# A change to a kernel

A Trainium2 kernel in raw Bass. Each change is traced through the code before it is run; then its result is given, and at the end why.

## The inputs

The reference program's inputs, by name, type and shape:

~~~text
x: float32 [64, 64, 256]
ctx_2048: float32 [64, 64, 256]
mask_1xSxS2_ff0: float32 [1, 64, 64]
L0_attn_W_in: float32 [256, 1288]
L0_attn_conv_w: float32 [768, 4]
L0_attn_conv_b: float32 [768]
L0_attn_dt_bias: float32 [8]
L0_attn_A_log: float32 [8]
L0_attn_D_param: float32 [8]
L0_attn_norm_w: float32 [512]
L0_attn_W_out: float32 [512, 256]
L0_xattn_Wq: float32 [256, 2048]
L0_xattn_bq: float32 [2048]
L0_xattn_Wk: float32 [256, 512]
L0_xattn_bk: float32 [512]
L0_xattn_Wv: float32 [256, 512]
L0_xattn_bv: float32 [512]
L0_xattn_Wo: float32 [2048, 256]
L0_xattn_qn_w: float32 [128]
L0_xattn_kn_w: float32 [128]
L0_ffn_w_gate: float32 [1024, 256]
L0_ffn_w_up: float32 [1024, 256]
L0_ffn_w_down: float32 [256, 1024]
L0_ffn_ln_weight: float32 [1024]
~~~

## The kernel

This version passes the check below. Parts that the changes do not touch are left out, as marked.

~~~python
from contextlib import ExitStack
import numpy as np
import concourse.bass as bass
from concourse import mybir
F32 = mybir.dt.float32
BF16 = mybir.dt.bfloat16
F32R = mybir.dt.float32r
ACT = mybir.ActivationFunctionType
ALU = mybir.AluOpType
AX = mybir.AxisListType
P = 128
SEQ = 64
D = 256
DC = D // P
PKW = 32
NG = P // PKW
DI = 512
NHM = 8
HP = DI // NHM
NCH = (DI + 2 * P) // P
XCH = DI // P
TAPS = 4
LN_EPS = 1e-5
NH, NKV, HD = 16, 4, 128
NPAIR = NH // 2
RMS_EPS = 1e-6
FF = 1024
FC = FF // P
QMAX = 127.0
QUANT_EPS = 1e-5
ROUND = 1.5 * 2.0 ** 23
ATANH = (0.33333320, 0.20003780, 0.14118310, 0.13425749)
LOG = 10
class Step:
    def __init__(self, sem, rate, k):
        self.sem, self.rate, self.k = sem, rate, k
def after(eng, step, tiles):
    if not isinstance(tiles, int) or tiles > 0:
        eng.wait_ge(step.sem, tiles * step.rate - (step.rate - step.k - 1))
def count(eng, step, value):
    if not isinstance(value, int) or value > 0:
        eng.wait_ge(step.sem, value)
def bcast(ap, shape):
    return ap.to_broadcast(shape)
def decoder_layer(nc, x, ctx_2048, mask, W_in, conv_w, conv_b, dt_bias, A_log, D_param, norm_w, W_out,
                  Wq, bq, Wk, bk, Wv, bv, Wo, qn_w, kn_w, w_gate, w_up, w_down, ln_weight, out):
    B = x.shape[0]
    TILES = B * SEQ // P
# ... lines 49 to 51 left out
    with ExitStack() as ctx:
        def sb(name, shape, dt=F32):
            return ctx.enter_context(nc.sbuf_tensor(name, shape, dt))
        def sem(name):
            return ctx.enter_context(nc.semaphore(name))
# ... lines 57 to 66 left out
        nw = sb("nw", [P, XCH])
        dtb = sb("dtb", [P, NHM])
        a_neg = sb("a_neg", [P, NHM])
        d_ch = sb("d_ch", [P, XCH])
        wq = sb("wq", [P, DC, NH * HD])
        wk_hi = sb("wk_hi", [P, DC, NKV * HD], F32R)
# ... lines 73 to 91 left out
        x1 = sb("x1", [P, D])
        m_st = sb("m_st", [P, 6])
        m_mv = sb("m_mv", [P, 4])
        m_xn = sb("m_xn", [P, D])
        m_xnT = sb("m_xnT", [P, DC, P])
        xc = sb("xc", [P, NCH, P])
        th = sb("th", [P, NCH, P])
        dts = sb("dts", [P, 12, NHM])
        later_r = sb("later_r", [P, P], F32R)
        dtA_hi = sb("dtA_hi", [P, NHM], F32R)
        dtA_lo = sb("dtA_lo", [P, NHM])
        seg_hi = sb("seg_hi", [P, NHM, SEQ], F32R)
        seg_lo = sb("seg_lo", [P, NHM, SEQ], F32R)
        decay = sb("decay", [P, NHM, SEQ])
        gm = sb("gm", [P, SEQ])
        mbd = sb("mbd", [P, NHM, P])
        xdt = sb("xdt", [P, NHM, HP])
        yT = sb("yT", [P, XCH, P])
        zs = sb("zs", [P, XCH, P])
        m_sq = sb("m_sq", [P, XCH, P])
        ssy = sb("ssy", [P, 3])
        c_in = sb("c_in", [P, D])
        x_x = sb("x_x", [P, D])
        x2 = sb("x2", [P, D])
        x_st = sb("x_st", [P, 6])
        x_mv = sb("x_mv", [P, 4])
        x_xn = sb("x_xn", [P, D])
        xcT = sb("xcT", [P, 2 * DC, P])
        c_hi = sb("c_hi", [P, DC, P], F32R)
        c_lo = sb("c_lo", [P, DC, P], F32R)
        kb = sb("kb", [P, NKV, HD])
# ... lines 123 to 148 left out
        h_sq = sb("h_sq", [P, FF])
        wv = h_sq[:].rearrange("p (c n) -> p c n", c=DC)
        w_stage = [qT[:].rearrange("p a h s -> p (a h s)"), q2[:].rearrange("p a h s -> p (a h s)"),
                   oT[:].rearrange("p h a s -> p (h a s)")]
        w_tern = [hl[:].bitcast(BF16), h[:].bitcast(BF16), hl[:].bitcast(BF16)]
        h_qb = sb("h_qb", [P, FF], BF16)
        h_qT = sb("h_qT", [P, FC, P], BF16)
        bank = [ctx.enter_context(nc.psum_tensor(f"bank{n}", [P, 512], F32)) for n in range(8)]
        M0, M1, M2, X0, X1, X2, F0, F1 = bank
        names = """p_waited v_waited g_waited sp_waited a_waited x_loaded c_loaded out_stored
          w_in_l w_conv w_skip w_out_l w_small w_q_l w_attn w_kv w_gate_l w_up_l w_down_l
          c_memset c_ident c_select c_later c_consts p_exp p_scaled p_wout p_qk p_hi p_lo
          q_sum q_tot q_step q_bf q_t q_evac
          xm_loaded m_stats+m_mean m_veps+m_rstd m_xn m_T m_xnT m_X2+m_Z+m_X1 m_tapb+m_tapa
          m_raw+m_rl+m_nabs m_u m_up+m_rec+m_ratio m_log m_dt+m_dtA m_dAh+m_dAl m_Rh+m_Rl m_seg m_E m_tz m_zs
          m_tap m_convb+m_conva m_tb+m_ta m_bc+m_xs m_G m_Gm+m_Ma m_Xtr m_Xdt
          m_Y m_y+m_yf m_sq m_ssy m_v4+m_ry m_out m_x1
          x_copy x_stats+x_mean x_veps+x_rstd x_xn x_T x_TT x_K+x_V x_kb+x_vb x_ksq x_kss x_kv+x_rk+x_kh
          x_chi+x_clo x_KT x_kT x_Q0+x_Q1+x_Q2+x_Q3 x_qb1 x_qb0+x_qb2+x_qb3 x_sq0+x_sq1+x_sq2+x_sq3 x_ss x_ssc x_ssT x_qv x_rq
          x_S0+x_S1 x_scaled0+x_scaled1 x_masked0+x_masked1 x_mx0+x_mx1 x_less0+x_less1 x_ex0+x_ex1
          x_sum0+x_inv0+x_sum1+x_inv1 x_p0+x_p1 x_PT0+x_PT1 x_pT0+x_pT1 x_O0+x_O1
          x_oT00+x_oT01+x_oT10+x_oT11 x_out x_x2
          f_copy f_stats+f_mean f_veps+f_rstd f_xn f_am+f_am2+f_r+f_s f_q1+f_q2 f_T f_qTc
          f_G0+f_U0+f_G1+f_U1 f_t0+f_t1 f_g0+f_h0+f_g1+f_h1 f_ss f_hl f_amh f_cs
          f_su+f_c+f_cc+f_css+f_var+f_rr+f_crr f_max+f_inv+f_dq+f_qs f_hq1+f_hq2 f_HT f_hT f_out f_x3""".split()
        s = {}
        for group in names:
            parts = group.split("+")
            shared = sem(group.replace("+", "_"))
            for k, part in enumerate(parts):
                s[part] = Step(shared, len(parts), k)
        x_Q = [s["x_Q0"], s["x_Q1"], s["x_Q2"], s["x_Q3"]]
        x_qb = [s["x_qb0"], s["x_qb1"], s["x_qb2"], s["x_qb3"]]
        x_q2 = [s["x_sq0"], s["x_sq1"], s["x_sq2"], s["x_sq3"]]
        x_S, x_s1, x_s2 = [s["x_S0"], s["x_S1"]], [s["x_scaled0"], s["x_scaled1"]], [s["x_masked0"], s["x_masked1"]]
        x_mx, x_s4, x_ex = [s["x_mx0"], s["x_mx1"]], [s["x_less0"], s["x_less1"]], [s["x_ex0"], s["x_ex1"]]
        x_sum, x_inv, x_p = [s["x_sum0"], s["x_sum1"]], [s["x_inv0"], s["x_inv1"]], [s["x_p0"], s["x_p1"]]
        x_PT, x_pT = [s["x_PT0"], s["x_PT1"]], [s["x_pT0"], s["x_pT1"]]
        x_O = [s["x_O0"], s["x_O1"]]
        x_oT = [[s["x_oT00"], s["x_oT01"]], [s["x_oT10"], s["x_oT11"]]]
        x_PTbank = [X1, F1]
        x_Obank = [[X2, X1], [X0, F1]]
        x_Qbank = [X0, X1, X2, X0]
        W_CONV, W_SKIP, W_SMALL, W_ATTN = 4, 3, 6, 3
        block = ctx.enter_context(nc.Block())
        def tiles(i):
            return [i + 2 - k if 0 <= i + 2 - k < TILES else None for k in range(7)]
        @block.sync
        def _(sp):
            def row(v, n):
                return v.rearrange("(o n) -> o n", o=1).to_broadcast([P, n])
            sp.dma_start(x_in[:], x_t[0]).then_inc(s["x_loaded"].sem, 16)
            sp.dma_start(w_in[:], W_in.rearrange("(c p) n -> p c n", p=P)).then_inc(s["w_in_l"].sem, 16)
            sp.dma_start(cw[:], conv_w.rearrange("(j p) w -> p j w", p=P)).then_inc(s["w_conv"].sem, 16)
            sp.dma_start(a_neg[:], row(A_log, NHM)).then_inc(s["w_conv"].sem, 16)
            sp.dma_start(dtb[:], row(dt_bias, NHM)).then_inc(s["w_conv"].sem, 16)
            sp.dma_start(cb[:], conv_b.rearrange("(j p) -> p j", p=P), allow_slow_non_contiguous=True).then_inc(s["w_conv"].sem, 16)
            for u in range(2):
                sp.dma_start(d_ch[u * HP:(u + 1) * HP, :],
                             D_param.rearrange("(j u) -> u j", u=2)[u:u + 1].to_broadcast([HP, XCH]),
                             allow_slow_non_contiguous=True).then_inc(s["w_skip"].sem, 16)
            sp.dma_start(nw[:], norm_w.rearrange("(j p) -> p j", p=P), allow_slow_non_contiguous=True).then_inc(s["w_skip"].sem, 16)
            sp.dma_start(w_out[:], W_out.rearrange("(j p) n -> p j n", p=P)).then_inc(s["w_out_l"].sem, 16)
            sp.dma_start(c_in[:], ctx_t[0]).then_inc(s["c_loaded"].sem, 16)
            def load_x(t):
                after(sp, s["m_xn"], t)
                sp.sem_inc(s["sp_waited"].sem, 1)
                count(sp, s["x_loaded"], t * 16)
                sp.sem_inc(s["sp_waited"].sem, 1)
                sp.dma_start(x_in[:], x_t[t]).then_inc(s["x_loaded"].sem, 16)
            def load_xm(t):
                after(sp, s["m_x1"], t)
                sp.sem_inc(s["sp_waited"].sem, 1)
                count(sp, s["xm_loaded"], t * 16)
                sp.sem_inc(s["sp_waited"].sem, 1)
                sp.dma_start(x_m[:], x_t[t]).then_inc(s["xm_loaded"].sem, 16)
            def load_ctx(t):
                after(sp, s["x_T"], t)
                sp.sem_inc(s["sp_waited"].sem, 1)
                count(sp, s["c_loaded"], t * 16)
                sp.sem_inc(s["sp_waited"].sem, 1)
                sp.dma_start(c_in[:], ctx_t[t]).then_inc(s["c_loaded"].sem, 16)
            def store(t):
                after(sp, s["f_x3"], t + 1)
                sp.sem_inc(s["sp_waited"].sem, 1)
                count(sp, s["out_stored"], t * 16)
                sp.sem_inc(s["sp_waited"].sem, 1)
                sp.dma_start(out_t[t], x3[:]).then_inc(s["out_stored"].sem, 16)
            def body(i):
                if not isinstance(i, int) or i + 2 < TILES:
                    load_x(i + 2)
                if not isinstance(i, int) or i < TILES:
                    load_xm(i)
                if not isinstance(i, int) or 0 < i < TILES:
                    load_ctx(i)
                if not isinstance(i, int) or i > 3:
                    store(i - 4)
# ... lines 246 to 249 left out
            sp.dma_start(wq[:], Wq.rearrange("(c p) n -> p c n", p=P)).then_inc(s["w_q_l"].sem, 16)
            sp.dma_start(bqT[:], bq.rearrange("(h p) -> p h", p=P), allow_slow_non_contiguous=True).then_inc(s["w_small"].sem, 16)
            sp.dma_start(qk_w[:, 0:1], qn_w.rearrange("(p o) -> p o", o=1)).then_inc(s["w_small"].sem, 16)
            sp.dma_start(qk_w[:, 1:2], kn_w.rearrange("(p o) -> p o", o=1)).then_inc(s["w_small"].sem, 16)
# ... lines 254 to 258 left out
            sp.dma_start(wo[:], Wo.rearrange("(h p) n -> p h n", p=P)).then_inc(s["w_attn"].sem, 16)
            for i in range(1, 5):
                body(i)
            with sp.Fori(5, TILES - 2) as i:
                body(i)
            for i in range(TILES - 2, TILES + 4):
                body(i)
            sp.wait_ge(s["out_stored"].sem, 16 * TILES)
        @block.gpsimd
        def _(pool):
            g = nc.gpsimd
            g.memset(ident[:], 0.0).then_inc(s["c_memset"].sem, 1)
            g.memset(ones[:], 1.0).then_inc(s["c_memset"].sem, 1)
            g.memset(minus_half[:], -0.5).then_inc(s["c_memset"].sem, 1)
            g.memset(pick[:], 0.0).then_inc(s["c_memset"].sem, 1)
            g.memset(mbd[:], 0.0).then_inc(s["c_memset"].sem, 1)
            pool.wait_ge(s["c_memset"].sem, 5)
            g.affine_select(out=ident[:], in_=ident[:], compare_op=ALU.not_equal, fill=1.0, base=0,
                            pattern=[[-1, P]], channel_multiplier=1).then_inc(s["c_ident"].sem, 1)
            g.affine_select(out=pick[:], in_=pick[:], compare_op=ALU.not_equal, fill=1.0, base=0,
                            pattern=[[1, 3], [-1, PKW]], channel_multiplier=0).then_inc(s["c_ident"].sem, 1)
            g.affine_select(out=later[:], in_=ones[:], compare_op=ALU.is_ge, fill=0.0,
                            base=-1, pattern=[[-1, P]], channel_multiplier=1).then_inc(s["c_select"].sem, 1)
            g.affine_select(out=upper[:], in_=ones[:], compare_op=ALU.is_ge, fill=0.0,
                            base=0, pattern=[[1, P]], channel_multiplier=-1).then_inc(s["c_select"].sem, 1)
            pool.wait_ge(s["c_ident"].sem, 2)
            g.tensor_copy(identb[:], ident[:]).then_inc(s["c_ident"].sem, 1)
            pool.wait_ge(s["c_ident"].sem, 3)
            pool.wait_ge(s["c_select"].sem, 5)
            g.memset(f_c[:], 0.0).then_inc(s["c_consts"].sem, 1)
            pool.wait_ge(s["w_conv"].sem, 16 * W_CONV)
            g.tensor_scalar(cw[:], cw[:], 0.5, None, ALU.mult).then_inc(s["p_scaled"].sem, 1)
# ... lines 291 to 293 left out
            def ready(step, tiles):
                after(pool, step, tiles)
                pool.sem_inc(s["g_waited"].sem, 1)
            def inv_sqrt(t, variance, veps, done, mv, eps):
                ready(variance, t + 1)
                g.tensor_scalar(mv[:, 2:3], mv[:, 1:2], eps, None, ALU.add).then_inc(veps.sem, 1)
                after(pool, veps, t + 1)
                g.tensor_tensor(mv[:, 3:4], mv[:, 2:3], minus_half[:, 0:1], ALU.pow).then_inc(done.sem, 1)
            def m_norm(t):
                inv_sqrt(t, s["m_mean"], s["m_veps"], s["m_rstd"], m_mv, LN_EPS)
            def m_dt_log(t):
                r, z = dts[:, 5, :], dts[:, 6, :]
                lo, hi, z2, r2 = dts[:, 7, :], dts[:, 10, :], dts[:, 3, :], dts[:, 4, :]
                ready(s["m_ratio"], t + 1)
                g.tensor_tensor(z, r, r, ALU.mult).then_inc(s["m_log"].sem, 1)
                count(pool, s["m_log"], t * LOG + 1)
                g.tensor_tensor(z2, z, z, ALU.mult).then_inc(s["m_log"].sem, 1)
                g.tensor_scalar(lo, z, ATANH[1], ATANH[0], ALU.mult, ALU.add).then_inc(s["m_log"].sem, 1)
                g.tensor_scalar(hi, z, ATANH[3], ATANH[2], ALU.mult, ALU.add).then_inc(s["m_log"].sem, 1)
                g.tensor_tensor(r2, r, r, ALU.add).then_inc(s["m_log"].sem, 1)
                count(pool, s["m_log"], t * LOG + 5)
                g.tensor_tensor(hi, hi, z2, ALU.mult).then_inc(s["m_log"].sem, 1)
                count(pool, s["m_log"], t * LOG + 6)
                g.tensor_tensor(lo, lo, hi, ALU.add).then_inc(s["m_log"].sem, 1)
                count(pool, s["m_log"], t * LOG + 7)
                g.tensor_tensor(lo, lo, z, ALU.mult).then_inc(s["m_log"].sem, 1)
                count(pool, s["m_log"], t * LOG + 8)
                g.tensor_tensor(lo, lo, r2, ALU.mult).then_inc(s["m_log"].sem, 1)
                count(pool, s["m_log"], t * LOG + 9)
                g.tensor_tensor(lo, lo, r2, ALU.add).then_inc(s["m_log"].sem, 1)
                count(pool, s["m_log"], t * LOG + 10)
                after(pool, s["m_rl"], t + 1)
                g.tensor_tensor(dts[:, 11, :], lo, dts[:, 8, :], ALU.add).then_inc(s["m_dt"].sem, 1)
                after(pool, s["m_dt"], t + 1)
                g.tensor_tensor(dts[:, 9, :], dts[:, 11, :], a_neg[:], ALU.mult).then_inc(s["m_dtA"].sem, 1)
                after(pool, s["m_Rl"], t)
                g.tensor_tensor(dtA_hi[:], dts[:, 11, :], a_neg[:], ALU.mult).then_inc(s["m_dAh"].sem, 1)
                after(pool, s["m_dtA"], t + 1)
                after(pool, s["m_dAh"], t + 1)
                g.tensor_tensor(dtA_lo[:], dts[:, 9, :], dtA_hi[:].bitcast(F32), ALU.subtract).then_inc(s["m_dAl"].sem, 1)
            def m_decay_in(t):
                after(pool, s["m_dAl"], t + 1)
                after(pool, s["m_seg"], t)
                g.tensor_tensor(seg_hi[:], bcast(causal[:, :].unsqueeze(1), [P, NHM, SEQ]),
                                bcast(dtA_hi[:].bitcast(F32).unsqueeze(2), [P, NHM, SEQ]), ALU.mult).then_inc(s["m_Rh"].sem, 1)
                g.tensor_tensor(seg_lo[:], bcast(causal[:, :].unsqueeze(1), [P, NHM, SEQ]),
                                bcast(dtA_lo[:].unsqueeze(2), [P, NHM, SEQ]), ALU.mult).then_inc(s["m_Rl"].sem, 1)
            def m_rms(t):
                ready(s["m_ssy"], t + 1)
                g.tensor_scalar(ssy[:, 1:2], ssy[:, 0:1], 1.0 / DI, 4.0 * LN_EPS, ALU.mult, ALU.add).then_inc(s["m_v4"].sem, 1)
                after(pool, s["m_v4"], t + 1)
                g.tensor_tensor(ssy[:, 2:3], ssy[:, 1:2], minus_half[:, 0:1], ALU.pow).then_inc(s["m_ry"].sem, 1)
            def x_norm(t):
                inv_sqrt(t, s["x_mean"], s["x_veps"], s["x_rstd"], x_mv, LN_EPS)
            def x_khat(t):
                ready(s["x_kss"], t + 1)
                g.tensor_scalar(kss[:, 1, :], kss[:, 0, :], 1.0 / HD, RMS_EPS, ALU.mult, ALU.add).then_inc(s["x_kv"].sem, 1)
                after(pool, s["x_kv"], t + 1)
                g.tensor_tensor(kss[:, 2, :], kss[:, 1, :], minus_half[:, 0:NKV], ALU.pow).then_inc(s["x_rk"].sem, 1)
                after(pool, s["x_rk"], t + 1)
                g.tensor_tensor(kb[:], kb[:], bcast(kss[:, 2, :].unsqueeze(2), [P, NKV, HD]),
                                ALU.mult).then_inc(s["x_kh"].sem, 1)
            def x_rms(t):
                after(pool, s["x_qv"], t + 1)
                g.tensor_tensor(rq[:, 1, :], rq[:, 0, :], minus_half[:, :], ALU.pow).then_inc(s["x_rq"].sem, 1)
            def x_split(t):
                after(pool, s["x_TT"], t + 1)
                ready(s["x_V"], t)
                g.tensor_copy(c_hi[:], xcT[:, DC:, :]).then_inc(s["x_chi"].sem, 1)
                after(pool, s["x_chi"], t + 1)
                g.tensor_tensor(c_lo[:], xcT[:, DC:, :], c_hi[:].bitcast(F32), ALU.subtract).then_inc(s["x_clo"].sem, 1)
            def x_mask(t, n):
                after(pool, x_s1[1], t + 1)
                g.tensor_tensor(pr_half[n], pr_half[n], bcast(mask2[:, :].unsqueeze(1), [P, NPAIR, SEQ]),
                                ALU.add).then_inc(x_s2[n].sem, 1)
            def x_sub(t, n):
                after(pool, x_mx[n], t + 1)
                g.tensor_tensor(pr_half[n], pr_half[n], bcast(mx[:, n, 0, :].unsqueeze(2), [P, NPAIR, SEQ]),
                                ALU.subtract).then_inc(x_s4[n].sem, 1)
            def x_prob(t, n):
                after(pool, x_inv[n], t + 1)
                g.tensor_tensor(pr_half[n], pr_half[n], bcast(mx[:, n, 2, :].unsqueeze(2), [P, NPAIR, SEQ]),
                                ALU.mult).then_inc(x_p[n].sem, 1)
            def f_norm(t):
                inv_sqrt(t, s["f_mean"], s["f_veps"], s["f_rstd"], f_mv, LN_EPS)
            def f_scales(t):
                ready(s["f_am2"], t + 1)
                g.tensor_scalar(f_sc[:, 5:6], f_c[:, 0:1], f_sc[:, 1:2], None, ALU.mult).then_inc(s["f_cs"].sem, 1)
                g.tensor_scalar(f_sc[:, 6:7], f_c[:, 1:2], f_sc[:, 1:2], None, ALU.mult).then_inc(s["f_su"].sem, 1)
                after(pool, s["f_cs"], t + 1)
                after(pool, s["f_su"], t + 1)
                g.tensor_tensor(f_sc[:, 7:8], f_sc[:, 5:6], f_sc[:, 6:7], ALU.mult).then_inc(s["f_c"].sem, 1)
# ... lines 386 to 397 left out
            def body(ms, mn, m, xa, xb, f, fb, first=None):
                if m is not None:
                    m_decay_in(m)
                if xa is not None:
                    x_norm(xa)
                if xb is not None:
                    x_mask(xb, 0)
                    x_mask(xb, 1)
                    x_sub(xb, 0)
                    x_sub(xb, 1)
                if f is not None:
                    f_norm(f)
                if xa is not None:
                    x_split(xa)
                if xb is not None:
                    x_prob(xb, 0)
                    x_prob(xb, 1)
                if first == 1:
                    pool.wait_ge(s["p_hi"].sem, 1)
                    g.tensor_tensor(wk_lo[:], wk, wk_hi[:].bitcast(F32), ALU.subtract).then_inc(s["p_lo"].sem, 1)
                    pool.wait_ge(s["p_hi"].sem, 2)
                    g.tensor_tensor(wv_lo[:], wv, wv_hi[:].bitcast(F32), ALU.subtract).then_inc(s["p_lo"].sem, 1)
                if f is not None:
                    f_scales(f)
                if ms is not None:
                    m_norm(ms)
                if m is not None:
                    m_rms(m)
                if xa is not None:
                    x_rms(xa)
                    x_khat(xa)
                if f is not None:
                    f_rms(f)
                if mn is not None:
                    m_dt_log(mn)
            m_norm(0)
            body(*tiles(-1))
            pool.wait_ge(s["w_out_l"].sem, 16)
            pool.wait_ge(s["w_skip"].sem, 16 * W_SKIP)
            g.tensor_tensor(w_out[:], w_out[:], bcast(nw[:, :].unsqueeze(2), [P, XCH, D]),
                            ALU.mult).then_inc(s["p_wout"].sem, 1)
            body(*tiles(0))
            pool.wait_ge(s["w_small"].sem, 16 * W_SMALL)
            g.tensor_tensor(qk_w[:, 2:3], qk_w[:, 0:1], qk_w[:, 1:2], ALU.mult).then_inc(s["p_qk"].sem, 1)
            pool.wait_ge(s["p_qk"].sem, 1)
            g.tensor_scalar(qk_w[:, 2:3], qk_w[:, 2:3], float(HD) ** -0.5, None, ALU.mult).then_inc(s["p_qk"].sem, 1)
            body(*tiles(1), first=1)
            pool.wait_ge(s["q_step"].sem, 9)
            g.tensor_scalar(f_c[:, 0:1], wmean[:, 0:1], 0.5 / QMAX, None, ALU.mult).then_inc(s["c_consts"].sem, 1)
            g.tensor_scalar(f_c[:, 1:2], wmean[:, 1:2], 1.0 / QMAX, None, ALU.mult).then_inc(s["c_consts"].sem, 1)
            g.tensor_scalar(f_c[:, 2:3], wmean[:, 2:3], 1.0 / QMAX, None, ALU.mult).then_inc(s["c_consts"].sem, 1)
            pool.wait_ge(s["c_consts"].sem, 4)
            for i in range(2, 5):
                body(*tiles(i))
# ... lines 452 to 456 left out
        def _(act):
# ... lines 458 to 461 left out
            def w_turned(n):
                for half in range(2):
                    act.wait_ge(s["q_t"].sem, 2 * n + half + 1)
                    w = (wgT, wuT, wdT)[n][:].rearrange("p a b -> p (a b)")
                    sc.copy(w[:, half * 1024:(half + 1) * 1024], (F0, F1)[half][:, :].bitcast(BF16)).then_inc(s["q_evac"].sem, 1)
            def x_keep(t):
                after(act, s["m_x1"], t + 1)
                after(act, s["x_x2"], t)
                sc.copy(x_x[:], x1[:]).then_inc(s["x_copy"].sem, 1)
            def f_keep(t):
                after(act, s["x_x2"], t + 1)
                after(act, s["f_x3"], t)
                sc.copy(x_f[:], x2[:]).then_inc(s["f_copy"].sem, 1)
            def m_xnT_copy(t):
                after(act, s["m_T"], t + 1)
                sc.copy(m_xnT[:], M0[:, 0:D].rearrange("p (c n) -> p c n", c=DC)).then_inc(s["m_xnT"].sem, 1)
            def m_dt_exp(t):
                after(act, s["m_nabs"], t + 1)
                sc.activation(dts[:, 2, :], dts[:, 1, :], ACT.Exp).then_inc(s["m_u"].sem, 1)
            def m_tap_bc(t):
                after(act, s["m_X2"], t + 1)
                after(act, s["m_raw"], t + 1)
                after(act, s["m_G"], t)
                for j in range(XCH, NCH):
                    last = sc.activation(xc[:, j, :], M0[:, (j - XCH) * P:(j - XCH + 1) * P], ACT.Identity,
                                         bias=cb[:, j:j + 1], scale=cw[:, j, TAPS - 1:TAPS])
                last.then_inc(s["m_tapb"].sem, 1)
# ... lines 489 to 495 left out
            def m_tanh_z(t):
                after(act, s["m_Z"], t + 1)
                after(act, s["m_yf"], t)
                sc.activation(zs[:], M1[:, :].rearrange("p (j n) -> p j n", j=XCH), ACT.Tanh, scale=0.5).then_inc(s["m_tz"].sem, 1)
            def m_tanh_bc(t):
                after(act, s["m_convb"], t + 1)
                sc.activation(th[:, XCH:NCH, :], xc[:, XCH:NCH, :], ACT.Tanh).then_inc(s["m_tb"].sem, 1)
            def m_tanh_x(t):
                after(act, s["m_conva"], t + 1)
                sc.activation(th[:, 0:XCH, :], xc[:, 0:XCH, :], ACT.Tanh).then_inc(s["m_ta"].sem, 1)
            def m_decay(t):
                after(act, s["m_seg"], t + 1)
                after(act, s["m_Ma"], t)
                sc.activation(decay[:], M1[:, :].rearrange("p (h l) -> p h l", h=NHM), ACT.Exp).then_inc(s["m_E"].sem, 1)
            def m_square(t):
                after(act, s["m_yf"], t + 1)
                after(act, s["m_ssy"], t)
                sc.activation(m_sq[:], yT[:], ACT.Square).then_inc(s["m_sq"].sem, 1)
            def x_T_copy(t):
                after(act, s["x_T"], t + 1)
                sc.copy(xcT[:], X2[:, :].rearrange("p (c n) -> p c n", c=2 * DC)).then_inc(s["x_TT"].sem, 1)
            def x_k_square(t):
                after(act, s["x_kb"], t + 1)
                sc.activation(ksq[:], kb[:], ACT.Square).then_inc(s["x_ksq"].sem, 1)
            def x_kT_copy(t):
                after(act, s["x_KT"], t + 1)
                sc.activation(kT[:], X2[:, :].rearrange("p (c n) -> p c n", c=NKV), ACT.Copy,
                              scale=qk_w[:, 2:3]).then_inc(s["x_kT"].sem, 1)
            def x_q_bias(t, g):
                after(act, x_Q[g], t + 1)
                for n in range(4):
                    last = sc.activation(qT[:, :, 4 * g + n, :], x_Qbank[g][:, n * P:(n + 1) * P].rearrange("p (a n) -> p a n", a=2),
                                         ACT.Identity, bias=bqT[:, 4 * g + n:4 * g + n + 1])
                last.then_inc(x_qb[g].sem, 1)
            def x_q_square(t, g):
                after(act, x_qb[g], t + 1)
                if g == 0:
                    after(act, s["x_ss"], t + 1)
                sc.activation(q2[:, :, 4 * g:4 * g + 4, :], qT[:, :, 4 * g:4 * g + 4, :], ACT.Square).then_inc(x_q2[g].sem, 1)
            def x_sums_copy(xa, m):
                after(act, s["x_ss"], (m if xa is None else xa + 1) + 1)
                sc.copy(ssr[:], M2[:, 0:2 * P]).then_inc(s["x_ssc"].sem, 1)
            def x_exp(t, n):
                after(act, x_s4[n], t + 1)
                sc.activation(pr_half[n], pr_half[n], ACT.Exp).then_inc(x_ex[n].sem, 1)
            def x_pT_copy(t, n):
                after(act, x_PT[n], t + 1)
                sc.copy(pT[:, 4 * n:4 * n + 4, :],
                        x_PTbank[n][:, :].rearrange("p (c n) -> p c n", c=4)).then_inc(x_pT[n].sem, 1)
            def x_o_copy(t, n, a):
                if (n, a) == (0, 0):
                    after(act, s["x_out"], t)
                after(act, x_O[n], t + 1)
                sc.copy(oT[:, 8 * n:8 * n + 8, a, :],
                        x_Obank[n][a][:, :].rearrange("p (h l) -> p h l", h=8)).then_inc(x_oT[n][a].sem, 1)
            def f_T_copy(t):
                after(act, s["f_T"], t + 1)
                sc.copy(f_qT[:], F0[:, 0:P].bitcast(BF16).rearrange("p (c n) -> p c n", c=DC)).then_inc(s["f_qTc"].sem, 1)
# ... lines 554 to 560 left out
            def f_square(t):
                after(act, s["f_h1"], t + 1)
                after(act, s["f_css"], t)
                sc.activation(h_sq[:], h[:], ACT.Square, accum_out=f_sc[:, 4:5]).then_inc(s["f_ss"].sem, 1)
            def f_hT_copy(t):
                after(act, s["f_HT"], t + 1)
                sc.copy(h_qT[:], F1[:, :].bitcast(BF16).rearrange("p (c n) -> p c n", c=FC)).then_inc(s["f_hT"].sem, 1)
# ... lines 568 to 653 left out
        def _(dve):
            v = nc.vector
            def statistics(t, src, st, mv, stats, mean):
                v.bn_stats(st[:], src).then_inc(stats.sem, 1)
                after(dve, stats, t + 1)
                dve.sem_inc(s["v_waited"].sem, 1)
                v.bn_aggr(mv[:, 0:2], st[:]).then_inc(mean.sem, 1)
            def normalise(t, src, mv, xn, rstd, done):
                after(dve, rstd, t + 1)
                v.tensor_scalar(xn[:], src, mv[:, 0:1], mv[:, 3:4], ALU.subtract, ALU.mult).then_inc(done.sem, 1)
            def m_spread(t):
                count(dve, s["x_loaded"], t * 16 + 16)
                v.bn_stats(m_st[:], x_in[:]).then_inc(s["m_stats"].sem, 1)
            def m_average(t):
                after(dve, s["m_stats"], t + 1)
                dve.sem_inc(s["v_waited"].sem, 1)
                v.bn_aggr(m_mv[:, 0:2], m_st[:]).then_inc(s["m_mean"].sem, 1)
            def m_norm(t):
                after(dve, s["m_T"], t)
                normalise(t, x_in[:], m_mv, m_xn, s["m_rstd"], s["m_xn"])
            def m_dt(t):
                after(dve, s["m_X2"], t + 1)
                v.tensor_tensor(dts[:, 0, :], M0[:, 2 * P:2 * P + NHM], dtb[:], ALU.add).then_inc(s["m_raw"].sem, 1)
                after(dve, s["m_raw"], t + 1)
                v.tensor_scalar(dts[:, 8, :], dts[:, 0, :], 0.0, None, ALU.max).then_inc(s["m_rl"].sem, 1)
# ... lines 679 to 687 left out
            def conv(t, bank, lo, hi, ready, done, base):
                after(dve, ready, t + 1)
                for back in range(1, TAPS):
                    if back > 1:
                        count(dve, s["m_tap"], t * 4 + base + back - 1)
                    for j in range(lo, hi):
                        o = xc[:, j, :].rearrange("p (a n) -> p a n", a=2)[:, :, back:]
                        src = bank[:, (j - lo) * P:(j - lo + 1) * P].rearrange("p (a n) -> p a n", a=2)[:, :, 0:SEQ - back]
                        last = v.scalar_tensor_tensor(out=o, in0=src, scalar=cw[:, j, TAPS - 1 - back:TAPS - back], in1=o,
                                                      op0=ALU.mult, op1=ALU.add)
                    last.then_inc((done if back == TAPS - 1 else s["m_tap"]).sem, 1)
            def m_conv_bc(t):
                conv(t, M0, XCH, NCH, s["m_tapb"], s["m_convb"], 0)
            def m_conv_x(t):
                conv(t, M2, 0, XCH, s["m_tapa"], s["m_conva"], 2)
            def m_silu_bc(t):
                after(dve, s["m_tb"], t + 1)
                v.scalar_tensor_tensor(out=xc[:, XCH:NCH, :], in0=th[:, XCH:NCH, :], scalar=1.0,
                                       in1=xc[:, XCH:NCH, :], op0=ALU.add, op1=ALU.mult).then_inc(s["m_bc"].sem, 1)
            def m_silu_x(t):
                after(dve, s["m_ta"], t + 1)
                v.scalar_tensor_tensor(out=xc[:, 0:XCH, :], in0=th[:, 0:XCH, :], scalar=1.0,
                                       in1=xc[:, 0:XCH, :], op0=ALU.add, op1=ALU.mult).then_inc(s["m_xs"].sem, 1)
            def m_silu_z(t):
                after(dve, s["m_tz"], t + 1)
                v.scalar_tensor_tensor(out=zs[:], in0=zs[:], scalar=1.0, in1=M1[:, :].rearrange("p (j n) -> p j n", j=XCH),
                                       op0=ALU.add, op1=ALU.mult).then_inc(s["m_zs"].sem, 1)
            def m_weights(t):
                after(dve, s["m_G"], t + 1)
                v.tensor_tensor(gm[:], M0[:, 320:320 + SEQ], causal[:], ALU.mult).then_inc(s["m_Gm"].sem, 1)
            def m_mix(t):
                after(dve, s["m_Gm"], t + 1)
                after(dve, s["m_E"], t + 1)
                v.tensor_tensor(mbd[0:SEQ, :, 0:SEQ], decay[0:SEQ, :, :],
                                bcast(gm[0:SEQ, :].unsqueeze(1), [SEQ, NHM, SEQ]), ALU.mult)
                v.tensor_tensor(mbd[SEQ:P, :, SEQ:P], decay[SEQ:P, :, :],
                                bcast(gm[SEQ:P, :].unsqueeze(1), [SEQ, NHM, SEQ]), ALU.mult).then_inc(s["m_Ma"].sem, 1)
            def m_xdt(t):
                after(dve, s["m_Xtr"], t + 1)
                after(dve, s["m_dt"], t + 1)
                v.tensor_tensor(xdt[:], M2[:, :].rearrange("p (h n) -> p h n", h=NHM), bcast(dts[:, 11, :].unsqueeze(2), [P, NHM, HP]),
                                ALU.mult).then_inc(s["m_Xdt"].sem, 1)
            def m_gate(t):
                after(dve, s["m_Y"], t + 1)
                after(dve, s["m_out"], t)
                after(dve, s["m_sq"], t)
                for j in range(XCH):
                    last = v.scalar_tensor_tensor(out=yT[:, j, :], in0=xc[:, j, :], scalar=d_ch[:, j:j + 1],
                                                  in1=M0[:, j * P:(j + 1) * P], op0=ALU.mult, op1=ALU.add)
                last.then_inc(s["m_y"].sem, 1)
                after(dve, s["m_y"], t + 1)
                v.tensor_tensor(yT[:], yT[:], zs[:], ALU.mult).then_inc(s["m_yf"].sem, 1)
            def m_total(t):
                after(dve, s["x_ssT"], t + 1)
                v.tensor_reduce(ssy[:, 0:1], M2[:, 2 * P:3 * P].rearrange("p (g r) -> p g r", g=NG)[:, :, 2],
                                AX.X, ALU.add).then_inc(s["m_ssy"].sem, 1)
            def m_residual(t):
                after(dve, s["m_out"], t + 1)
                after(dve, s["m_ry"], t + 1)
                count(dve, s["xm_loaded"], t * 16 + 16)
                after(dve, s["x_copy"], t)
                v.scalar_tensor_tensor(out=x1[:], in0=M2[:, 0:D], scalar=ssy[:, 2:3], in1=x_m[:],
                                       op0=ALU.mult, op1=ALU.add).then_inc(s["m_x1"].sem, 1)
            def x_stats(t):
                after(dve, s["m_x1"], t + 1)
                statistics(t, x1[:], x_st, x_mv, s["x_stats"], s["x_mean"])
            def x_norm(t):
                normalise(t, x1[:], x_mv, x_xn, s["x_rstd"], s["x_xn"])
            def x_kv(t):
                after(dve, s["x_K"], t + 1)
                v.tensor_tensor(kb[:].rearrange("p a b -> p (a b)"), X2[:, :], bk_r[:], ALU.add).then_inc(s["x_kb"].sem, 1)
            def x_vb_add(t):
                after(dve, s["x_V"], t + 1)
                v.tensor_tensor(vb[:], X0[:, :], bv_r[:], ALU.add).then_inc(s["x_vb"].sem, 1)
            def x_k_sum(t):
                after(dve, s["x_ksq"], t + 1)
                v.tensor_reduce(kss[:, 0, :], ksq[:], AX.X, ALU.add).then_inc(s["x_kss"].sem, 1)
            def x_q_bias(t, g):
                after(dve, x_Q[g], t + 1)
                v.tensor_tensor(qT[:, :, 4 * g:4 * g + 4, :].rearrange("p a h n -> p h a n"),
                                x_Qbank[g][:, :].rearrange("p (h a n) -> p h a n", h=4, a=2),
                                bcast(bqT[:, 4 * g:4 * g + 4].unsqueeze(2).unsqueeze(3), [P, 4, 2, SEQ]),
                                ALU.add).then_inc(x_qb[g].sem, 1)
            def x_q_mean(t):
                after(dve, s["x_ssT"], t + 2)
                v.tensor_scalar(rq[:, 0, :].rearrange("p (a r g) -> p a r g", a=2, r=2),
                                M2[:, 2 * P:4 * P].rearrange("p (a g r) -> p a r g", a=2, g=NG)[:, :, 0:2, :],
                                1.0 / HD, RMS_EPS, ALU.mult, ALU.add).then_inc(s["x_qv"].sem, 1)
            def x_scale(t, a):
                after(dve, x_S[a], t + 1)
                after(dve, s["x_rq"], t + 1)
                v.tensor_tensor(pr[:, :, a, :], (X0, X1)[a][:, :].rearrange("p (j e) -> p j e", j=NPAIR),
                                bcast(rq[:, 1, a * NPAIR:(a + 1) * NPAIR].unsqueeze(2), [P, NPAIR, SEQ]),
                                ALU.mult).then_inc(x_s1[a].sem, 1)
            def x_max(t, n):
                after(dve, x_s2[n], t + 1)
                v.tensor_reduce(mx[:, n, 0, :], pr_half[n], AX.X, ALU.max).then_inc(x_mx[n].sem, 1)
            def x_total(t, n):
                after(dve, x_ex[n], t + 1)
                v.tensor_reduce(mx[:, n, 1, :], pr_half[n], AX.X, ALU.add).then_inc(x_sum[n].sem, 1)
                after(dve, x_sum[n], t + 1)
                v.reciprocal(mx[:, n, 2, :], mx[:, n, 1, :]).then_inc(x_inv[n].sem, 1)
            def x_residual(t):
                after(dve, s["x_out"], t + 1)
                after(dve, s["x_copy"], t + 1)
                after(dve, s["f_copy"], t)
                v.tensor_tensor(x2[:], X1[:, 0:D], x_x[:], ALU.add).then_inc(s["x_x2"].sem, 1)
            def f_stats(t):
                after(dve, s["x_x2"], t + 1)
                statistics(t, x2[:], f_st, f_mv, s["f_stats"], s["f_mean"])
            def f_norm(t):
                normalise(t, x2[:], f_mv, f_xn, s["f_rstd"], s["f_xn"])
            def f_range(t):
                after(dve, s["f_xn"], t + 1)
                v.tensor_reduce(f_sc[:, 0:1], f_xn[:], AX.X, ALU.max, apply_absolute_value=True).then_inc(s["f_am"].sem, 1)
                after(dve, s["f_am"], t + 1)
                v.tensor_scalar(f_sc[:, 1:2], f_sc[:, 0:1], QUANT_EPS, None, ALU.max).then_inc(s["f_am2"].sem, 1)
# ... lines 805 to 808 left out
            def f_quant(t):
                after(dve, s["f_s"], t + 1)
                v.tensor_scalar(f_xn[:], f_xn[:], f_sc[:, 3:4], ROUND, ALU.mult, ALU.add).then_inc(s["f_q1"].sem, 1)
                after(dve, s["f_q1"], t + 1)
                v.tensor_scalar(f_qb[:], f_xn[:], ROUND, None, ALU.subtract).then_inc(s["f_q2"].sem, 1)
# ... lines 814 to 821 left out
            def f_weight(t):
                after(dve, s["f_h1"], t + 1)
                v.tensor_tensor(hl[:], h[:], lnw[:], ALU.mult).then_inc(s["f_hl"].sem, 1)
            def f_hquant(t):
                after(dve, s["f_hl"], t + 1)
                v.tensor_reduce(f_sc[:, 13:14], hl[:], AX.X, ALU.max, apply_absolute_value=True).then_inc(s["f_amh"].sem, 1)
                after(dve, s["f_amh"], t + 1)
                after(dve, s["f_crr"], t + 1)
# ... lines 830 to 848 left out
            def w_sum(n):
                dve.wait_ge((s["w_gate_l"], s["w_up_l"], s["w_down_l"])[n].sem, 16)
                v.tensor_reduce(wsum[:, n:n + 1], w_stage[n], AX.X, ALU.add, apply_absolute_value=True).then_inc(s["q_sum"].sem, 1)
            def w_scale(n):
                dve.wait_ge(s["q_tot"].sem, n + 1)
# ... lines 854 to 964 left out
            body(*tiles(-1), first=-1)
            dve.wait_ge(s["w_skip"].sem, 16 * W_SKIP)
            body(*tiles(0), first=0)
            dve.wait_ge(s["w_small"].sem, 16 * W_SMALL)
# ... lines 969 to 978 left out
        def _(pe):
            mm = nc.tensor.matmul
            def split_product(out, left, right, first, last):
                mm(out, left[0], right[0], start=first, stop=False)
                mm(out, left[0], right[1], start=False, stop=False)
                return mm(out, left[1], right[0], start=False, stop=last)
            def m_transpose(t):
                after(pe, s["m_xn"], t + 1)
                after(pe, s["m_Gm"], t)
                for c in range(DC):
                    last = nc.tensor.transpose(M0[:, c * P:(c + 1) * P], m_xn[:, c * P:(c + 1) * P], ident[:])
                last.then_inc(s["m_T"].sem, 1)
            def m_project_bc(t):
                after(pe, s["m_xnT"], t + 1)
                after(pe, s["m_y"], t)
                for j in range(XCH, NCH):
                    for c in range(DC):
                        mm(M0[:, (j - XCH) * P:(j - XCH + 1) * P], w_in[:, c, DI + j * P:DI + (j + 1) * P],
                           m_xnT[:, c, :], start=(c == 0), stop=(c == DC - 1))
                for c in range(DC):
                    last = mm(M0[:, 2 * P:2 * P + NHM], m_xnT[:, c, :], w_in[:, c, DI + NCH * P:],
                              start=(c == 0), stop=(c == DC - 1))
                last.then_inc(s["m_X2"].sem, 1)
            def m_project_x(t):
                after(pe, s["m_x1"], t)
                for j in range(XCH):
                    for c in range(DC):
                        last = mm(M2[:, j * P:(j + 1) * P], w_in[:, c, DI + j * P:DI + (j + 1) * P],
                                  m_xnT[:, c, :], start=(c == 0), stop=(c == DC - 1))
                last.then_inc(s["m_X1"].sem, 1)
            def m_project_z(t):
                after(pe, s["m_E"], t)
                after(pe, s["m_xnT"], t + 1)
                for j in range(XCH):
                    for c in range(DC):
                        last = mm(M1[:, j * P:(j + 1) * P], w_in[:, c, j * P:(j + 1) * P], m_xnT[:, c, :],
                                  start=(c == 0), stop=(c == DC - 1))
                last.then_inc(s["m_Z"].sem, 1)
            def m_segments(t):
                after(pe, s["m_Rl"], t + 1)
                after(pe, s["m_zs"], t + 1)
                mm(M1[:, :], later_r[:], seg_hi[:].rearrange("p h l -> p (h l)"), start=True, stop=False)
                mm(M1[:, :], later_r[:], seg_lo[:].rearrange("p h l -> p (h l)"), start=False, stop=True).then_inc(s["m_seg"].sem, 1)
            def m_scores(t):
                after(pe, s["m_bc"], t + 1)
                for a in range(2):
                    half = slice(a * SEQ, (a + 1) * SEQ)
                    last = mm(M0[half, 320:320 + SEQ], xc[:, XCH, half], xc[:, XCH + 1, half], start=True, stop=True)
                last.then_inc(s["m_G"].sem, 1)
            def m_x_turn(t):
                after(pe, s["m_xs"], t + 1)
                for j in range(XCH):
                    last = nc.tensor.transpose(M2[:, j * P:(j + 1) * P], xc[:, j, :], ident[:])
                last.then_inc(s["m_Xtr"].sem, 1)
            def m_mix(t, mn):
                if mn is not None:
                    after(pe, s["m_xnT"], mn + 1)
                after(pe, s["m_Ma"], t + 1)
                after(pe, s["m_Xdt"], t + 1)
                for n in range(NHM):
                    last = mm(M0[(n % 2) * HP:(n % 2 + 1) * HP, (n // 2) * P:(n // 2 + 1) * P], xdt[:, n, :], mbd[:, n, :],
                              start=True, stop=True)
                last.then_inc(s["m_Y"].sem, 1)
            def m_output(t, xa):
                if xa is not None:
                    after(pe, s["x_qv"], xa + 1)
                after(pe, s["m_ssy"], t + 1)
                after(pe, s["m_yf"], t + 1)
                for j in range(XCH):
                    last = mm(M2[:, 0:D], yT[:, j, :], w_out[:, j, :], start=(j == 0), stop=(j == XCH - 1))
                last.then_inc(s["m_out"].sem, 1)
            def x_transpose(t):
                after(pe, s["x_xn"], t + 1)
                count(pe, s["c_loaded"], t * 16 + 16)
                after(pe, s["x_kT"], t)
                for c in range(DC):
                    nc.tensor.transpose(X2[:, c * P:(c + 1) * P], x_xn[:, c * P:(c + 1) * P], ident[:])
# ... lines 1056 to 1058 left out
            def x_queries(t, g):
                if g == 0:
                    after(pe, s["x_scaled0"], t)
                    after(pe, s["x_TT"], t + 1)
                elif g == 1:
                    after(pe, s["x_scaled1"], t)
                elif g == 3:
                    after(pe, x_qb[0], t + 1)
                for n in range(4 * g, 4 * g + 4):
                    for c in range(DC):
                        last = mm(x_Qbank[g][:, (n % 4) * P:(n % 4 + 1) * P], wq[:, c, n * HD:(n + 1) * HD],
                                  xcT[:, c, :], start=(c == 0), stop=(c == DC - 1))
                last.then_inc(x_Q[g].sem, 1)
            def x_sums(xa, m):
                if m is not None:
                    after(pe, s["m_Xdt"], m + 1)
                if xa is not None:
                    after(pe, x_q2[3], xa + 1)
                    for r in range(2):
                        for g in range(NG):
                            j = r * NG + g
                            last = mm(M2[g * PKW:(g + 1) * PKW, 0:2 * P], pick[:, r, :],
                                      q2[:, :, 2 * j:2 * j + 2, :].rearrange("p a h s -> p a (h s)"),
                                      start=(r == 0), stop=(r == 1 and m is None))
                if m is not None:
                    after(pe, s["m_sq"], m + 1)
                    for g in range(NG):
                        last = mm(M2[g * PKW:(g + 1) * PKW, 0:P], pick[:, 2, :], m_sq[:, g, :], start=xa is None, stop=True)
                last.then_inc(s["x_ss"].sem, 1)
            def x_sums_turn(xa, m):
                after(pe, s["x_ssc"], (m if xa is None else xa + 1) + 1)
                pe.sem_inc(s["p_waited"].sem, 1)
                for a in range(2 if xa is not None else 1):
                    last = nc.tensor.transpose(M2[:, 2 * P + a * P:2 * P + (a + 1) * P],
                                               ssr[:, a * P:(a + 1) * P], ident[:])
                last.then_inc(s["x_ssT"].sem, 1)
# ... lines 1095 to 1107 left out
            def x_k_turn(t):
                after(pe, s["x_kh"], t + 1)
                for n in range(NKV):
                    last = nc.tensor.transpose(X2[:, n * P:(n + 1) * P], kb[:, n, :], ident[:])
                last.then_inc(s["x_KT"].sem, 1)
            def x_scores(t, a):
# ... lines 1114 to 1118 left out
                for j in range(NPAIR):
                    for u in range(2):
                        last = mm((X0, X1)[a][u * SEQ:(u + 1) * SEQ, j * SEQ:(j + 1) * SEQ], qT[:, a, 2 * j + u, :],
                                  kT[:, j // 2, a * SEQ:(a + 1) * SEQ], start=True, stop=True)
                last.then_inc(x_S[a].sem, 1)
            def x_p_turn(t, n, xa):
# ... lines 1125 to 1170 left out
            def f_h_turn(t):
                after(pe, s["f_hq2"], t + 1)
                for j in range(FC):
                    last = nc.tensor.transpose(F1[:, j * 64:(j + 1) * 64].bitcast(BF16), h_qb[:, j * P:(j + 1) * P], identb[:])
                last.then_inc(s["f_HT"].sem, 1)
# ... lines 1176 to 1181 left out
            def w_total(n):
                pe.wait_ge(s["q_sum"].sem, n + 1)
                if n == 2:
                    pe.wait_ge(s["q_evac"].sem, 2)
                mm(F0[:, n:n + 1], ones[:], wsum[:, n:n + 1], start=True, stop=True).then_inc(s["q_tot"].sem, 1)
            def w_turn(n):
                pe.wait_ge(s["q_bf"].sem, n + 1)
# ... lines 1189 to 1290 left out
_INS = ['x', 'ctx_2048', 'mask_1xSxS2_ff0', 'L0_attn_W_in', 'L0_attn_conv_w', 'L0_attn_conv_b', 'L0_attn_dt_bias',
# ... lines 1292 to 1294 left out
def kernel(**inputs):
# ... lines 1296 to 1299 left out
    for name in _INS:
        a = np.ascontiguousarray(inputs[name])
        arrays[f"in_{name}"] = a
        args.append(nc.dram_tensor(f"in_{name}", a.shape, mybir.dt.from_np(a.dtype), kind="ExternalInput").ap())
    shape = inputs["x"].shape
    args.append(nc.dram_tensor("out", shape, F32, kind="ExternalOutput").ap())
# ... lines 1306 to 1309 left out
~~~

## The check

Each version is built for the chip and then run in the instruction-level simulator with its race detector on. The run must end, and the outputs must be finite and agree with the reference within bounds. A version can fail by a data race, a semaphore race, a deadlock, NaN or inf, wrong values, a read of memory that it has not written, or a refusal by the build. The simulator fills memory that was never written with NaN and refuses most reads of bytes that still belong to an earlier tile. The race detector takes semaphore waits and drains, with what follows from them, as order. Queue order serves between TensorE's matmuls and transposes, except in the row-tile case below; on another engine it does not order a compute instruction's write after an earlier compute instruction's read, whatever the distance. It also counts as data races, when nothing orders them, two engines on one PSUM bank and 32-partition quadrant, reads included; two matmuls from different row tiles of one tiling mode into one bank and quadrant; and two Pool instructions in which different Q7 cores both read or both write the same 16 partitions, the cores being counted from each operand's start partition. A wait on an engine's compute instruction covers its earlier compute instructions. Most reads of SBUF or PSUM bytes last written under another tensor's name are refused, padding included.

## Change 1, to the kernel above

~~~diff
--- before.py
+++ after.py
@@ -104,7 +104,7 @@
         seg_lo = sb("seg_lo", [P, NHM, SEQ], F32R)
         decay = sb("decay", [P, NHM, SEQ])
         gm = sb("gm", [P, SEQ])
-        mbd = sb("mbd", [P, NHM, P])
+        mw = sb("mw", [P, NHM, SEQ])
         xdt = sb("xdt", [P, NHM, HP])
         yT = sb("yT", [P, XCH, P])
         zs = sb("zs", [P, XCH, P])
@@ -271,8 +271,7 @@
             g.memset(ones[:], 1.0).then_inc(s["c_memset"].sem, 1)
             g.memset(minus_half[:], -0.5).then_inc(s["c_memset"].sem, 1)
             g.memset(pick[:], 0.0).then_inc(s["c_memset"].sem, 1)
-            g.memset(mbd[:], 0.0).then_inc(s["c_memset"].sem, 1)
-            pool.wait_ge(s["c_memset"].sem, 5)
+            pool.wait_ge(s["c_memset"].sem, 4)
             g.affine_select(out=ident[:], in_=ident[:], compare_op=ALU.not_equal, fill=1.0, base=0,
                             pattern=[[-1, P]], channel_multiplier=1).then_inc(s["c_ident"].sem, 1)
             g.affine_select(out=pick[:], in_=pick[:], compare_op=ALU.not_equal, fill=1.0, base=0,
@@ -718,10 +717,8 @@
             def m_mix(t):
                 after(dve, s["m_Gm"], t + 1)
                 after(dve, s["m_E"], t + 1)
-                v.tensor_tensor(mbd[0:SEQ, :, 0:SEQ], decay[0:SEQ, :, :],
-                                bcast(gm[0:SEQ, :].unsqueeze(1), [SEQ, NHM, SEQ]), ALU.mult)
-                v.tensor_tensor(mbd[SEQ:P, :, SEQ:P], decay[SEQ:P, :, :],
-                                bcast(gm[SEQ:P, :].unsqueeze(1), [SEQ, NHM, SEQ]), ALU.mult).then_inc(s["m_Ma"].sem, 1)
+                after(dve, s["m_Y"], t)
+                v.tensor_tensor(mw[:], decay[:], bcast(gm[:, :].unsqueeze(1), [P, NHM, SEQ]), ALU.mult).then_inc(s["m_Ma"].sem, 1)
             def m_xdt(t):
                 after(dve, s["m_Xtr"], t + 1)
                 after(dve, s["m_dt"], t + 1)
@@ -1035,9 +1032,12 @@
                     after(pe, s["m_xnT"], mn + 1)
                 after(pe, s["m_Ma"], t + 1)
                 after(pe, s["m_Xdt"], t + 1)
-                for n in range(NHM):
-                    last = mm(M0[(n % 2) * HP:(n % 2 + 1) * HP, (n // 2) * P:(n // 2 + 1) * P], xdt[:, n, :], mbd[:, n, :],
-                              start=True, stop=True)
+                for j in range(XCH):
+                    for a in range(2):
+                        rows = slice(a * SEQ, (a + 1) * SEQ)
+                        for u in range(2):
+                            last = mm(M0[u * HP:(u + 1) * HP, j * P + a * SEQ:j * P + (a + 1) * SEQ], xdt[rows, 2 * j + u, :],
+                                      mw[rows, 2 * j + u, :], start=True, stop=True)
                 last.then_inc(s["m_Y"].sem, 1)
             def m_output(t, xa):
                 if xa is not None:
~~~

### Trace

1. The diff, in order.
- Hunk 1: SBUF tensor `mbd` [128, 8, 128] is replaced by `mw` [128, 8, 64], both F32.
- Hunk 2: the GpSimd memset of `mbd` goes, and the Pool wait on `c_memset` drops from 5 to 4.
- Hunk 3: DVE `m_mix` gains `after(dve, s["m_Y"], t)`. Two half-partition multiplies into `mbd` become one 128-partition multiply into `mw`. `m_Ma` still rises once per tile.
- Hunk 4: PE `m_mix` goes from 8 matmuls over K=128 to 4·2·2 = 16 matmuls over K=64. These read `xdt[rows, ...]` and `mw[rows, ...]` and write 64x64 blocks of bank `M0`. `m_Y` still rises once, on the last.

2. Space. `mbd` took 8·128·4 = 4096 bytes per partition and `mw` takes 8·64·4 = 2048. The allocation shrinks, so no sum is needed.

3. The Pool constants. The memsets remaining before the wait are `ident`, `ones`, `minus_half` and `pick`: four increments, and `pool.wait_ge(s["c_memset"].sem, 4)` needs all four. The two in-place `affine_select` calls and the two reading `ones` still follow every memset they depend on. Could another engine wait on `c_memset` for 5? No printed line does; some setup lines are left out and are not guessed at. `pool.wait_ge(s["c_select"].sem, 5)` concerns another semaphore, which the change does not touch.

4. Does `mw` need the zero fill that `mbd` had? `mbd` was block diagonal: rows 0..63 filled columns 0..63, rows 64..127 filled columns 64..127, and the zeros kept the two sequences apart. `mw[:]` is written whole by `v.tensor_tensor(mw[:], decay[:], bcast(gm[:, :]...))`: 128 partitions × 8 × 64 elements. Its first reader is PE `m_mix(0)`, behind `after(pe, s["m_Ma"], t + 1)`, which is `m_Ma` ≥ 2 (group `m_Gm+m_Ma`, rate 2, k=1). Every byte is therefore written under the name `mw` before it is read.

5. The DVE multiply itself. Shapes are `decay` [128, 8, 64] and `gm` broadcast to [128, 8, 64]. Both inputs start at partition 0 in SBUF, so both start in one quadrant. `decay` comes from ACT `m_decay`, waited through `m_E`; `gm` from DVE `m_weights`, waited through `m_Gm`. Both waits stand. The removed half multiplies took no wait with them, and ACT `m_decay` at tile t+1 still waits through `m_Ma` for the completed read of `decay`.

6. The new wait: can it lock? At t=0, `after` is skipped for an integer 0. At t=1 it needs `m_Y` ≥ 1, which is tile 0's PE `m_mix`; that needs `m_Ma` ≥ 2 and `m_Xdt` of tile 0, neither dependent on tile 1's DVE work. DVE `m_gate(0)` also awaits `m_Y` of tile 0. A middle t=5 needs `m_Y` ≥ 5, the fifth tile's finish. At the last tile the pattern is the same. No printed line forms a cycle, though DVE `body` is left out. The wait also orders the overwrite of `mw` after the matmuls that read it.

7. Values. With j=0, a=0, u=0: `xdt[0:64, 0, :]` is [64, 64] and `mw[0:64, 0, :]` is [64, 64], output `M0[0:64, 0:64]`. With a=1, u=0: `xdt[64:128, 0, :]`, `mw[64:128, 0, :]`, output `M0[0:64, 64:128]`. With a=0, u=1: head 1 into `M0[64:128, 0:64]`. The last trip j=3, a=1, u=1 is head 7 into `M0[64:128, 448:512]`. The old product over 128 rows added only zeros from the other sequence, so the sums agree and the layout matches what `m_gate` reads at `M0[:, j * P:(j + 1) * P]`.

8. Accumulation bits. All 16 are `start=True, stop=True` on disjoint blocks. The Trainium skill's PSUM page says that a first matmul clears the status bits of the whole bank on the quadrants it writes, but not the data. Nothing accumulates here afterwards, so a clearing by a neighbour loses nothing.

9. Operand legality. Stationary and moving start at the same partition, 0 or 64; outputs start at 0 or 64. Those are legal row and column tile positions. N is 64, within one bank.

10. What happens between neighbours in the PE queue? The four matmuls of j=0 run in this order:
- (a0,u0): SBUF rows 0..63, output partitions 0..63: row tile 0, PSUM quadrants 0 and 1.
- (a0,u1): SBUF rows 0..63, output partitions 64..127: row tile 0, quadrants 2 and 3.
- (a1,u0): SBUF rows 64..127, output partitions 0..63: row tile 64, quadrants 0 and 1.
- (a1,u1): SBUF rows 64..127, output partitions 64..127: row tile 64, quadrants 2 and 3.

The array is in a 64x64 tiling, all outputs are in bank `M0`, 128·4·4 = 2048 bytes. So (a0,u0) and (a1,u0) come from different row tiles into the same bank and the same quadrants. Their columns, 0..63 and 64..127, are disjoint. Does that save them? The skill's PSUM page says that different row tiles may not access the same bank at the same time, that software must order them, and that two such writes into one bank and quadrant raise the collision error. Disjoint columns remain inside that bank and quadrant.

11. Is anything ordering them? Between the matmuls of the loop stands no semaphore wait: the three `after` calls precede the loop, and only `last.then_inc(s["m_Y"].sem, 1)` follows it. Queue order is all that remains, and the check excludes it across row tiles. The old loop contracted over all 128 partitions (`xdt[:, n, :]`, `mbd[:, n, :]`), hence one row tile and column tiles only. `m_scores` likewise contracts over all of `xc[:, XCH, half]`. The new row slices are what introduce a second row tile.

12. Does the conflict recur? Yes: (a1,u0) of j=0 is followed by (a0,u0) of j=1, again row tile 64 then row tile 0 into quadrants 0 and 1. It exists already at tile 0, in the first call of PE `m_mix`, whatever the schedule of the other engines.

13. Remaining neighbours. The reader of this output in `M0`: DVE `m_gate` waits `m_Y`, on the last matmul. Since that increment sits on row tile 64, the last row tile 0 matmul is a lesser concern beside the pair above. Writers into `M0` earlier in the tile are full-row operations and bring no further finding.

14. Weighing. Values, zero fill, counts and buffer reuse all close. The fault is the unordered pair of matmuls from row tiles 0 and 64 into bank `M0`, quadrants 0 and 1 (and 2 and 3), certain at the first `m_mix`. Results may be numerically right, yet the race detector should report a PSUM conflict between two TensorE instructions. The forecast is a data race.

Verdict before the run: it fails with a data race (chance of passing: 6 in 100).

### Result

The version failed with a data race.

~~~text
PsumBankConflict: PSUM bank conflict (core 0): PE WRITE(bank0) and the earlier PE WRITE(bank0) both use PSUM bank 0, partitions 0-31, and nothing orders them: the earlier instruction is PE instruction #36 and engine PE is only synchronized with PE instructions through #35. PSUM collision: two Tensor Engine matmuls from different row tiles (stationary operands at SBUF partitions 0 and 64, tiling mode 64x64) write the same PSUM bank quadrant (partitions 0-63 and 0-63) without ordering. The PE array runs different row tiles of one tiling mode concurrently; on trn2 this is NRT error 1004 (PSUM_COLLISION) at 4 or more fp32 columns per matmul and silently wrong sums at 1-2 columns.
Prior Instruction I-3511 :  PE Matmult wait:S[m_Xdt]>=1 out=[dt.float32@bank0_set:[[512, 64], [1, 64]]] in=[dt.float32@mw_set:[[512, 64], [1, 64]], dt.float32@xdt_set:[[512, 64], [1, 64]]] start_tensor_calc=True stop_tensor_calc=True tile_size=(64, 64) tile_position=(0, 0) 
Current Instruction I-3513 :  PE Matmult out=[dt.float32@bank0_set+64:[[512, 64], [1, 64]]] in=[dt.float32@mw_set+32768:[[512, 64], [1, 64]], dt.float32@xdt_set+32768:[[512, 64], [1, 64]]] start_tensor_calc=True stop_tensor_calc=True tile_size=(64, 64) tile_position=(64, 0) 
Prior Instruction Traceback:
  File 
~~~

## Trying a fix

Steps 10 and 11 found it. I-3511, `tile_position=(0, 0)`, and I-3513, `tile_position=(64, 0)` at `bank0_set+64`, are (a0,u0) and (a1,u0) of j=0; PE is synchronized only through #35, before #36. A repair needs one completion wait between all a=0 and a=1 matmuls.

~~~diff
--- before.py
+++ after.py
@@ -163,5 +163,5 @@
           m_raw+m_rl+m_nabs m_u m_up+m_rec+m_ratio m_log m_dt+m_dtA m_dAh+m_dAl m_Rh+m_Rl m_seg m_E m_tz m_zs
           m_tap m_convb+m_conva m_tb+m_ta m_bc+m_xs m_G m_Gm+m_Ma m_Xtr m_Xdt
-          m_Y m_y+m_yf m_sq m_ssy m_v4+m_ry m_out m_x1
+          m_Ya+m_Y m_y+m_yf m_sq m_ssy m_v4+m_ry m_out m_x1
           x_copy x_stats+x_mean x_veps+x_rstd x_xn x_T x_TT x_K+x_V x_kb+x_vb x_ksq x_kss x_kv+x_rk+x_kh
           x_chi+x_clo x_KT x_kT x_Q0+x_Q1+x_Q2+x_Q3 x_qb1 x_qb0+x_qb2+x_qb3 x_sq0+x_sq1+x_sq2+x_sq3 x_ss x_ssc x_ssT x_qv x_rq
@@ -1033,11 +1033,13 @@
                 after(pe, s["m_Ma"], t + 1)
                 after(pe, s["m_Xdt"], t + 1)
-                for j in range(XCH):
-                    for a in range(2):
-                        rows = slice(a * SEQ, (a + 1) * SEQ)
+                for a in range(2):
+                    rows = slice(a * SEQ, (a + 1) * SEQ)
+                    if a == 1:
+                        after(pe, s["m_Ya"], t + 1)
+                    for j in range(XCH):
                         for u in range(2):
                             last = mm(M0[u * HP:(u + 1) * HP, j * P + a * SEQ:j * P + (a + 1) * SEQ], xdt[rows, 2 * j + u, :],
                                       mw[rows, 2 * j + u, :], start=True, stop=True)
-                last.then_inc(s["m_Y"].sem, 1)
+                    last.then_inc(s[("m_Ya", "m_Y")[a]].sem, 1)
             def m_output(t, xa):
                 if xa is not None:
~~~

PE waits for `m_Ya` at 2t+1 before its first row-64 matmul, covering all eight row-0 matmuls. `m_Y` now means 2t+2, which `after` computes. The next tile's row-0 writes follow `m_Ma`, which DVE raises after `m_Y`, so neither order nor counts race. The semaphore total is unchanged. The remaining risk is a left-out line that counts `m_Y` directly or a hidden second fault; both look small. Chance of passing: 88 in 100.

The patched version passed the check.

The run confirms that a completion wait between the two row tiles cures the fault; the patched version was not run on a chip. It gives up the overlap of the a=0 and a=1 matmuls and keeps the compact `mw`. "A repair needs one completion wait" is too narrow, since separate banks would also do. The forecast named left-out `m_Y` counts as a risk only. No other printed place shows the slip.

## Why change 1 failed

Different row tiles of one tiling mode may not write one bank and quadrant unordered: the check's text and the Trainium skill's PSUM page agree, and neither exempts disjoint columns. The former loop contracted over all 128 partitions, so it had a single row tile.

A chip would likely raise the error too: the skill page measured error 1004 at four or more fp32 columns, and each matmul here writes 64 (this kernel not run there).

The trace in hindsight. Steps 10 and 11 decided it, and both hold. Step 6 is incomplete: PE `m_mix` also waits for `m_xnT` of `mn`, the next tile, and that does hang on the next tile's DVE work (`m_norm`, through `m_xn` and `m_T`). It makes no cycle, since DVE `m_mix` of that tile needs the same `m_norm` first. Step 13 leaves a "lesser concern" that is none: a wait on an engine's compute instruction covers its earlier compute instructions, so `m_Y` on the last matmul covers the row tile 0 matmuls too.

The patched version keeps `after(dve, s["m_Y"], t)`, the four-increment `c_memset` wait and the `xdt` and `mw` slices, and it passes. That settles the lock doubt of step 6 and bears out steps 3 and 7 in this check. The clash that step 10 implies in quadrants 2 and 3 is not in the message; it follows from the same rule, and the same wait orders it.

To carry over. When a full-height matmul is split into row slices starting at different partitions, list the bank and quadrants each row tile writes; two row tiles of one tiling mode need separate banks or quadrants, or a completion wait or an explicit drain between them, even when their columns are disjoint.
